# A change to a kernel

A Trainium2 kernel in raw Bass. Each change is traced through the code before it is run; then its result is given, and at the end why.

## The inputs

From the reference program:

~~~python
kernel_name = 'mk_hybrid_d1_jaxref_r8_3f8856'
~~~

The reference program's inputs, by name, type and shape:

~~~text
L0_attn_a_x: float32 [2, 1024, 128]
L0_attn_a_norm_w: float32 [128]
L0_attn_a_in_proj_w: float32 [512, 128]
L0_attn_a_conv_w: float32 [256, 1, 4]
L0_attn_a_conv_b: float32 [256]
L0_attn_a_x_proj_w: float32 [40, 256]
L0_attn_a_dt_proj_w: float32 [256, 8]
L0_attn_a_dt_proj_b: float32 [256]
L0_attn_a_A_log: float32 [256, 16]
L0_attn_a_D: float32 [256]
L0_attn_a_out_proj_w: float32 [128, 256]
L0_attn_b_norm_w: float32 [128]
L0_attn_b_in_proj_w: float32 [772, 128]
L0_attn_b_conv_w: float32 [512, 4]
L0_attn_b_conv_b: float32 [512]
L0_attn_b_dt_bias: float32 [4]
L0_attn_b_A_log: float32 [4]
L0_attn_b_D: float32 [4]
L0_attn_b_ssm_norm_w: float32 [256]
L0_attn_b_out_proj_w: float32 [128, 256]
L0_attn_b_post_norm_w: float32 [128]
L0_attn_b_gate_w: float32 [384, 128]
L0_attn_b_up_w: float32 [384, 128]
L0_attn_b_down_w: float32 [128, 384]
L0_ffn_gate_weight: float32 [8, 128]
L0_ffn_shared_gate_up: float32 [1876, 128]
L0_ffn_shared_down: float32 [128, 938]
L0_ffn_experts_gate_up: float32 [8, 1876, 128]
L0_ffn_experts_down: float32 [8, 128, 938]
~~~

## The kernel

This version passes the check below. Parts that the changes do not touch are left out, as marked.

~~~python
import itertools
from contextlib import ExitStack
import numpy as np
import concourse.bass as bass
from concourse import mybir
F32 = mybir.dt.float32
F32R = mybir.dt.float32r
I32 = mybir.dt.int32
ALU = mybir.AluOpType
ACT = mybir.ActivationFunctionType
AX = mybir.AxisListType
P = 128
BATCH, SEQ = 2, 1024
T = BATCH * SEQ
# ... lines 15 to 23 left out
EXPERTS = 8
# ... lines 25 to 31 left out
TT = T // P
TILES = NI + 1
RING = 3
GATHERS = 8
SLOT_TILES = (TOP * T + EXPERTS * (P - 1)) // P
# ... lines 37 to 39 left out
NFC = EXPERTS + TT + SLOT_TILES + EXPERTS - 1 + SLOT_TILES + 2 + P
# ... lines 41 to 58 left out
def load_stage(k, d):
# ... lines 60 to 68 left out
    k.x_loaded = [k.sem(f"x_loaded{c}") for c in range(NCH)]
# ... lines 70 to 73 left out
    k.places = k.sb("places", [P, TOP * TT + SLOT_TILES])
    k.cent = k.sb("cent", [P, P])
    k.one = k.sb("one", [P, P])
    k.w_gate = k.sb("w_gate", [P, EXPERTS])
# ... lines 78 to 82 left out
    k.outputs_sent = k.sem("outputs_sent")
    k.gathered = [k.sem(f"gathered{b}") for b in range(GATHERS)]
# ... lines 85 to 87 left out
    with nc.Block() as block:
        @block.sync
        def _(sp):
            for c in range(NCH):
                sp.dma_start(k.x[:, cols(c)], d["xT"][:, cols(c)]).then_inc(k.x_loaded[c], 16)
# ... lines 93 to 214 left out
def mixer_a_stage(k, d):
# ... lines 216 to 231 left out
    RING = 4
# ... lines 233 to 251 left out
    c_sb = sb("c_sb", [P, RING, CH])
# ... lines 253 to 263 left out
    c_loaded = [sem(f"c_loaded{i}") for i in range(RING)]
    b_loaded = [sem(f"b_loaded{i}") for i in range(2)]
    fed_by_pool = sem("fed_by_pool")
    norm = Norm(k, "na", sem, sq_at=lambda c: delta[:, 0, cols(c)], joint_at=lambda c: du[:, 0, cols(c)],
                plain_at=lambda c: du[:, 1, cols(c)],
                place=lambda c: xp[:, c // 2, PADC + (c % 2) * CH:PADC + (c % 2 + 1) * CH], small=k.eps[:, 1:2],
                loaded=k.x_loaded)
# ... lines 271 to 276 left out
    with stage, nc.Block() as block:
        @block.sync
        def _(sp):
# ... lines 280 to 287 left out
            for g in range(NCH):
# ... lines 289 to 291 left out
                for n in range(NST):
                    m = g * NST + n
                    if m >= RING:
                        sp.wait_ge(hc_ready, (m - RING + 1) * FT)
                    sp.dma_start(c_sb[:, m % RING, :], c_rows[NST + n:NST + n + 1, cols(g)].partition_broadcast(P))\
                        .then_inc(c_loaded[m % RING], 16)
# ... lines 298 to 655 left out
        def _(pool):
# ... lines 657 to 680 left out
            def half_sequence(g):
                for s in range(STEPS):
# ... lines 683 to 688 left out
                    if f == 0:
                        pool.wait_ge(c_loaded[i % RING], (i // RING + 1) * 16)
                    if m >= WAITING:
                        pool.wait_ge(y_added, m - WAITING + 1)
                    nc.gpsimd.tensor_tensor(hc[:, m % WAITING, :], h[:, s % DEPTH, :], c_sb[:, i % RING, :], ALU.mult)\
# ... lines 694 to 717 left out
def ffn_stage(k, d, which, tag, cleared, ready, out=None, logs=None, following=None):
# ... lines 719 to 726 left out
    raw_ring, ring = k.twin(tag + "_ring", [P, RING, EW], stage)
# ... lines 728 to 735 left out
    table = sb("table", [1, 2 * SLOT_TILES + EXPERTS], I32)
    logit, prob, chosen, rank, spare, place = [sb(n, [P, TT, EXPERTS]) for n in
                                               "logit prob chosen rank spare place".split()]
    hits, hit_place = [sb(n, [P, TOP, TT, EXPERTS]) for n in ("hits", "hit_place")]
    top, den, first_max = [sb(n, [P, TT]) for n in "top den first_max".split()]
    best, weights, slot_f, tiles_below, lane = [sb(n, [P, TOP, TT]) for n in
                                                "best weights slot_f tiles_below lane".split()]
    weight_hi, weight_lo = [sb(n, [P, TOP, TT], F32R) for n in ("weight_hi", "weight_lo")]
    total, upto, keep, more = [sb(n, [P, EXPERTS, TT]) for n in "total upto keep more".split()]
    tiles, tiles_upto = [sb(n, [P, EXPERTS]) for n in ("tiles", "tiles_upto")]
    past = sb("past", [1, SLOT_TILES, EXPERTS - 1])
# ... lines 747 to 752 left out
    PAIRS, SLOTS = TOP * TT, SLOT_TILES + 1
    spots = ring[:, RING - 1, 0:3 * PAIRS * SLOTS].rearrange("p (b w j) -> p b w j", b=PAIRS, w=3)
    passed = raw_ring[:, RING - 1, 3 * PAIRS * SLOTS:3 * PAIRS * SLOTS + PAIRS * (SLOTS + 1)]\
# ... lines 756 to 758 left out
    x_loaded = k.gathered
    def gathered(j):
        before = len(range(j % GATHERS, SLOT_TILES, GATHERS))
        return 16 * (j // GATHERS + 1 + which * before)
    w_loaded = sems(" ".join(f"w_loaded{b}" for b in range(RING)))
    out_loaded = sems(" ".join(f"out_loaded{g}" for g in range(NCH)))
    plain_loaded, centred, squared, var_ready, log_done, rstd_ready, normed, x_high, x_low, logits_ready, tokens_turned, \
        tokens_copied, rows_stored, step, exp_ready, chosen_ready, counts_ready, spots_ready, found_ready, \
        source_ready, share_ready, table_ready, w_high, w_ready, g_ready, gu_ready, silu_done, prod_done, high_ready, \
        low_ready, summed, x_added, rest_zero, x_turned, xt_high, xt_low, gates_ready, ups_ready, gates_silu, \
        prods_ready, prods_turned, q_high, q_low, cross_ready, outs_ready, both_ready, tokens_ready, out_added, \
        stored = sems(
            "plain_loaded centred squared var_ready log_done rstd_ready normed x_high x_low logits_ready tokens_turned "
            "tokens_copied rows_stored router_step exp_ready chosen_ready counts_ready spots_ready found_ready "
            "source_ready share_ready table_ready w_high w_ready g_ready gu_ready silu_done prod_done high_ready "
# ... lines 774 to 779 left out
    sent = k.outputs_sent
    sent_before = 16 * SLOT_TILES * which
# ... lines 782 to 791 left out
    VAR = (5, 6, 7, 4) if logs is None else (5, 6, 3, 1)
    def pace(q):
        return 0 if q <= 3 else 5 if q < 9 else 1 if q < PLAIN else 3
    plain_dn = prods[:, 1, :].rearrange("p (i m) -> p i m", i=TILES)
    def split(n):
        return max(0, n - PLAIN)
    L = EXPERTS
    N = TT * EXPERTS
    FOUND = 3 * N
    at = L + TT
    thresholds = k.fc[:, L:at]
    numbers = k.fc[0:1, at:at + SLOT_TILES]
    ring_steps = k.fc[0:1, at + SLOT_TILES:at + SLOT_TILES + EXPERTS - 1]
    at += SLOT_TILES + EXPERTS - 1
    edges = k.fc[:, at:at + SLOTS + 1]
    lane_numbers = k.fc[:, at + SLOTS + 1:]
    def sq(c):
        return norm_sq[:, c // 2, (c % 2) * CH:(c % 2 + 1) * CH]
    def rs(c):
        if c < ready:
            return logs[:, c, :]
        return norm_rs[:, c // 2, (c % 2) * CH:(c % 2 + 1) * CH]
    def gate_at(q, m):
        return prods[0:m, 0, (q % 2) * CH:(q % 2 + 1) * CH]
    def up_at(q, m):
        return ps[0:m, UPS[q % 3], :]
    def p_at(half, q, m):
        n = (q if q < NPRE else q + 2) % 4
        return half[0:m, n // 2, (n % 2) * CH:(n % 2 + 1) * CH]
    def k_of(i):
        return P if i < NI else TAIL
    def wide(v):
        return v[:, :].unsqueeze(2).to_broadcast([P, TT, EXPERTS])
    def down_of(ring, place):
        return ring[:, place, 2 * GW:EW].rearrange("p (i h m) -> p i h m", i=TILES, h=2)
    with stage, nc.Block(no_gpsimd_drain=True) as block:
        @block.sync
        def _(sp):
            def load_expert(n):
                place = (n - 1) % RING
                low, dn, done = raw_ring[:, place, GW:2 * GW], down_of(raw_ring, place), w_loaded[place]
                sp.dma_start(low[:, 0:INTER], d["gu"][n - 1, :, 0:INTER]).then_inc(done, 16)
                sp.dma_start(low[:, INTER:GW], d["gu"][n - 1, :, INTER:GW]).then_inc(done, 16)
                sp.dma_start(dn[:, :, 1, :], d["dn"][n, :, :].rearrange("(i p) m -> p i m", p=P)).then_inc(done, 16)
            sp.dma_start(plain_dn[:, :, :], d["dn"][0, :, :].rearrange("(i p) m -> p i m", p=P)).then_inc(plain_loaded, 16)
            load_expert(1)
            load_expert(2)
            for used in cleared:
                sp.sem_clear(used)
            for c in range(NCH):
                sp.wait_ge(tokens_copied, c + 1)
                for a in range(TOP):
                    r = 1 + a * T + c * CH
                    sp.dma_start(k.xn_rows[r:r + CH, :].rearrange("(t p) m -> p t m", p=P),
                                 tokens[:, 4 * c:4 * c + 4, :]).then_inc(rows_stored, 16)
            sp.wait_ge(found_ready, 1)
            load_expert(3)
            sp.wait_ge(table_ready, 1)
            for n in range(RING + 1, EXPERTS + 1):
                at = 2 * SLOT_TILES + n - RING
                first = sp.value_load(table[0:1, at:at + 1], min_val=1, max_val=SLOT_TILES)
                sp.wait_ge(summed, first + NPRE)
                load_expert(n)
            sp.wait_ge(sent, sent_before + 16 * SLOT_TILES)
            for g in range(NCH):
                for a in range(TOP):
                    r = a * T + g * CH
                    sp.dma_start(both[:, a, 4 * g:4 * g + 4, :],
                                 k.token_rows[r:r + CH, :].rearrange("(t p) m -> p t m", p=P))\
                        .then_inc(out_loaded[g], 16)
            if following is not None:
                sp.dma_start(following.w_in[:, :], d["w_inB"]).then_inc(next_loaded, 16)
                sp.dma_start(following.head_rows[:, :, :].rearrange("p a b -> p (a b)"), d["headsB"].partition_broadcast(P))\
                    .then_inc(next_loaded, 16)
                sp.dma_start(following.w_out[:, :, :], d["w_outB"]).then_inc(next_loaded, 16)
                sp.wait_ge(next_loaded, 48)
            if out is not None:
                for g in range(NCH):
                    sp.wait_ge(out_added, g + 1)
                    sp.dma_start(out[:, cols(g)], k.x[:, cols(g)]).then_inc(stored, 16)
# ... lines 872 to 877 stand in the diff
                raw, raw_dn = raw_ring[:, place, GW:2 * GW], down_of(raw_ring, place)
                pool.wait_ge(w_loaded[place], 48 * ((n - 1) // RING + 1))
                nc.gpsimd.tensor_copy(high, raw).then_inc(w_high, 1)
                nc.gpsimd.tensor_copy(dn[:, :, 0, :], raw_dn[:, :, 1, :]).then_inc(w_high, 1)
                pool.wait_ge(w_high, 2 * n - 1)
                nc.gpsimd.tensor_tensor(low, raw, high.bitcast(F32), ALU.subtract)
                pool.wait_ge(w_high, 2 * n)
                nc.gpsimd.tensor_tensor(dn[:, :, 1, :], raw_dn[:, :, 1, :], dn[:, :, 0, :].bitcast(F32),
                                        ALU.subtract).then_inc(w_ready, 1)
            split_expert(1)
            pool.wait_ge(k.first_row, 16)
            pool.wait_ge(rows_stored, 16 * TOP * NCH)
            pool.wait_ge(source_ready, 1)
# ... lines 891 to 912 stand in the diff
                nc.gpsimd.tensor_tensor(both[:, 0, part, :], both[:, 0, part, :], both[:, 1, part, :], ALU.add)\
                    .then_inc(both_ready, 1)
        @block.tensor
        def _(pe):
            def centre(c):
                nc.tensor.matmul(ps[:, CENT[c], :], k.cent[:, :], k.x[:, cols(c)], start=True, stop=True)\
                    .then_inc(centred, 1)
            def variance(c):
                pe.wait_ge(squared, c - ready + 1)
                nc.tensor.matmul(ps[:, VAR[c], :], k.ones[:, :], sq(c), start=True, stop=True)\
                    .then_inc(var_ready, 1)
            def logits_of(c):
                if c >= done:
                    pe.wait_ge(normed, c + 1 - done)
                for t in range(4 * c, 4 * c + 4):
                    last = nc.tensor.matmul(ps[:, R, t * EXPERTS:(t + 1) * EXPERTS], k.xn[:, t * P:(t + 1) * P],
                                            k.w_gate[:, :], start=True, stop=True)
                last.then_inc(logits_ready, 1)
            def turn_tokens(c):
                if c:
                    pe.wait_ge(tokens_copied, c)
                for t in range(4):
                    last = nc.tensor.transpose(ps[:, XT, t * P:(t + 1) * P],
                                               k.xn[:, (4 * c + t) * P:(4 * c + t + 1) * P], k.eye[:, :])
                last.then_inc(tokens_turned, 1)
            def product(out, w_hi, w_lo, v_hi, v_lo, start, stop):
                nc.tensor.matmul(out, w_hi, v_hi, start=start, stop=False)
                nc.tensor.matmul(out, w_hi, v_lo, start=False, stop=False)
                return nc.tensor.matmul(out, w_lo, v_hi, start=False, stop=stop)
            def gate_up(q):
                c, i = divmod(q, TILES)
                xs = (x_hi[:, cols(c)], x_lo[:, cols(c)])
                pe.wait_ge(x_low, c + 1)
                if logs is None and q == 1:
                    pe.wait_ge(normed, 1)
                if logs is not None and q == 1:
                    pe.wait_ge(log_done, 2)
                if logs is not None and q == 2:
                    pe.wait_ge(normed, NCH)
                if q >= 2:
                    pe.wait_ge(prod_done, q - 1)
                if split(q - 2):
                    pe.wait_ge(low_ready, split(q - 2))
                if q == NPRE:
                    pe.wait_ge(prods_ready, 2 * SLOT_TILES)
                if q == NPRE + 2:
                    pe.wait_ge(outs_ready, SLOT_TILES)
                if i < NI:
                    a = i * P
                    product(ps[:, G + q % 2, :], k.sh_gu[:, 0, a:a + P], k.sh_gu[:, 1, a:a + P], *xs, True, True)\
                        .then_inc(g_ready, 1)
                    a += NI * P
                    product(up_at(q, P), k.sh_gu[:, 0, a:a + P], k.sh_gu[:, 1, a:a + P], *xs, True, True)\
                        .then_inc(gu_ready, 1)
                else:
                    a, m = 2 * NI * P, UT + TAIL
                    product(ps[0:m, G + q % 2, :], k.sh_gu[:, 0, a:a + m], k.sh_gu[:, 1, a:a + m], *xs, True, True)\
                        .then_inc(g_ready, 1)
            def down(q):
                c, i = divmod(q, TILES)
                if q == TILES:
                    pe.wait_ge(tokens_copied, NCH)
                if q == 2 * TILES:
                    pe.wait_ge(x_added, 1)
                if q < PLAIN:
                    pe.wait_ge(prod_done, q + 1)
                    nc.tensor.matmul(ps[:, SUMS[c], :], plain_dn[:, i, :], p_at(norm_sq, q, P),
                                     start=(i == 0), stop=(i == TILES - 1)).then_inc(summed, 1)
                    return
                pe.wait_ge(low_ready, split(q + 1))
                product(ps[:, SUMS[c], :], k.sh_dn[:, i, 0, :], k.sh_dn[:, i, 1, :],
                        p_at(q_hi, q, P), p_at(q_lo, q, P), i == 0, i == TILES - 1).then_inc(summed, 1)
            def count():
                pe.wait_ge(chosen_ready, 1)
                flat = chosen[:, :, :].rearrange("p t e -> p (t e)")
                nc.tensor.matmul(ps[:, R, N:2 * N], k.masks[:, 0, :], flat, start=True, stop=True)
                nc.tensor.matmul(ps[:, R, 2 * N:3 * N], k.one[:, :], flat, start=True, stop=True)\
                    .then_inc(counts_ready, 1)
            def find_tokens():
                pe.wait_ge(spots_ready, 1)
# ... lines 993 to 1006 left out
            def ring_place(j):
                return pe.value_load(table[0:1, SLOT_TILES + j:SLOT_TILES + j + 1], min_val=0, max_val=RING - 1)
# ... lines 1009 to 1023 left out
            def turn_row(j):
                pe.wait_ge(x_loaded[j % GATHERS], gathered(j))
# ... lines 1026 to 1032 left out
            def expert_of(j):
                experts = pe.value_load(table[0:1, j:j + 1], min_val=1, max_val=EXPERTS)
# ... lines 1035 to 1090 left out
            pe.wait_ge(share_ready, 1)
# ... lines 1092 to 1134 left out
        def _(act):
# ... lines 1136 to 1229 left out
            act.wait_ge(share_ready, 1)
# ... lines 1231 to 1267 left out
        def _(dve):
# ... lines 1269 to 1281 left out
            def softmax():
                dve.wait_ge(logits_ready, NCH)
                logits = ps[:, R, 0:N].rearrange("p (t e) -> p t e", e=EXPERTS)
# ... lines 1285 to 1296 left out
            def choose(left, n):
# ... lines 1298 to 1304 left out
                then(nc.vector.tensor_tensor(rank[:, :, :], rank[:, :, :],
                                             k.fc[:, 0:L].unsqueeze(1).to_broadcast([P, TT, EXPERTS]), ALU.mult))
# ... lines 1307 to 1313 left out
            def route():
# ... lines 1315 to 1330 left out
                then(nc.vector.tensor_tensor(weights[:, :, :], best[:, :, :],
                                             den[:, :].unsqueeze(1).to_broadcast([P, TOP, TT]), ALU.mult))
# ... lines 1333 to 1342 left out
                then(nc.vector.tensor_copy(total[:, :, :],
                                           ps[:, R, 2 * N:3 * N].rearrange("p (t e) -> p e t", e=EXPERTS)))
# ... lines 1345 to 1351 left out
                then(nc.vector.tensor_tensor(more[:, :, :], upto[:, :, TT - 1:TT].to_broadcast([P, EXPERTS, TT]),
                                             thresholds.unsqueeze(1).to_broadcast([P, EXPERTS, TT]), ALU.is_gt))
# ... lines 1354 to 1356 left out
                then(nc.vector.tensor_tensor(place[:, :, :], ps[:, R, N:2 * N].rearrange("p (t e) -> p t e", e=EXPERTS),
# ... lines 1358 to 1360 left out
                then(nc.vector.tensor_tensor_scan(tiles_upto[:, :], k.one[:, 0:EXPERTS], tiles[:, :], 0.0,
# ... lines 1362 to 1368 left out
                then(nc.vector.scalar_tensor_tensor(out=upto[:, :, :],
                                                    in0=tiles[:, :].unsqueeze(2).to_broadcast([P, EXPERTS, TT]),
# ... lines 1371 to 1377 left out
                then(nc.vector.tensor_tensor(hit_place[:, :, :, :], hits[:, :, :, :],
                                             place[:, :, :].unsqueeze(1).to_broadcast([P, TOP, TT, EXPERTS]), ALU.mult))
# ... lines 1380 to 1418 left out
            def fill_table():
                shape = [1, SLOT_TILES, EXPERTS - 1]
                then(nc.vector.tensor_tensor(past[:, :, :], numbers.unsqueeze(2).to_broadcast(shape),
                                             tiles[0:1, 1:EXPERTS].unsqueeze(1).to_broadcast(shape), ALU.is_ge))
# ... lines 1423 to 1441 left out
            def find_sources():
# ... lines 1443 to 1451 left out
                nc.vector.tensor_tensor(share[:, :], share[:, :], LO, ALU.add).then_inc(share_ready, 1)
# ... lines 1453 to 1575 left out
def mixer_b_stage(k, d, spent, logs, given):
# ... lines 1577 to 1593 left out
    dt, dt_log, dta, dt_end, e_end = [sb(n, [P, TT, HEADS]) for n in "dt dt_log dta dt_end e_end".split()]
    dta_hi, dta_lo = [sb(n, [P, TT, HEADS], F32R) for n in ("dta_hi", "dta_lo")]
# ... lines 1596 to 1662 left out
    with stage, nc.Block() as block:
# ... lines 1664 to 1670 left out
        def _(pe):
# ... lines 1672 to 1682 left out
            def rotate(n):
# ... lines 1684 to 1691 left out
                if n == NCH:
                    pe.wait_ge(scaled, NCH)
                    for t in range(TT):
# ... lines 1695 to 1706 left out
            def ends():
# ... lines 1708 to 1710 left out
                for i, which in enumerate((one, later)):
                    out = ps[:, M, i * TT * HEADS:(i + 1) * TT * HEADS]
# ... lines 1713 to 1741 left out
            def chunk_outputs(c):
# ... lines 1743 to 1756 left out
                if c == TT - 1:
# ... lines 1758 to 1837 left out
            for c in range(TT):
                if c + 1 < TT:
# ... lines 1840 to 1848 left out
            pe.wait_ge(toks_ready, TT)
# ... lines 1850 to 1872 left out
        def _(act):
# ... lines 1874 to 1982 left out
            nc.scalar.activation(flat(e_end), ps[:, M, 0:TT * HEADS], ACT.Exp).then_inc(ends_done, 1)
            ends = ps[:, M, TT * HEADS:2 * TT * HEADS]
            nc.scalar.activation(ends, ends, ACT.Exp).then_inc(ends_done, 1)
            for c in range(TT):
# ... lines 1987 to 2033 left out
        def _(pool):
# ... lines 2035 to 2069 left out
            for c in range(TT):
                if c + 1 < TT:
# ... lines 2072 to 2086 left out
        def _(dve):
# ... lines 2088 to 2097 left out
            def dt_bias():
                dve.wait_ge(dt_ready, 1)
                nc.vector.tensor_tensor(dt[:, :, :], ps[:, ROT + NCH % 2, 0:TT * HEADS].rearrange("p (t h) -> p t h", h=HEADS),
                                        head_rows[:, 0, :].unsqueeze(1).to_broadcast([P, TT, HEADS]), ALU.add)\
                    .then_inc(dt_step, 1)
            def decays():
# ... lines 2104 to 2110 left out
                nc.vector.tensor_tensor(dta[:, :, :], dt[:, :, :],
                                        neg_a[:, :].unsqueeze(1).to_broadcast([P, TT, HEADS]), ALU.mult)\
# ... lines 2113 to 2211 left out
            nc.vector.tensor_tensor(dt_end[:, :, :].rearrange("p t h -> p (t h)"), dt[:, :, :].rearrange("p t h -> p (t h)"),
                                    ps[:, M, TT * HEADS:2 * TT * HEADS], ALU.mult).then_inc(dt_end_ready, 1)
            dve.wait_ge(dt_end_ready, 1)
            prepare(0)
            for c in range(TT):
                if c + 1 < TT:
# ... lines 2218 to 2265 left out
def layout(i):
# ... lines 2267 to 2300 left out
    m["dn"] = np.zeros((1 + EXPERTS, TILES * P, P), np.float32)
# ... lines 2302 to 2304 left out
    more = np.arange(TT) * P
    more[0] = -1
    place = np.arange(EXPERTS) % RING
    m["fc"] = np.concatenate([np.arange(EXPERTS, 0, -1), more, np.arange(SLOT_TILES), np.diff(place),
                              np.arange(SLOT_TILES + 2) * P, np.arange(P) - P]).astype(np.float32)
    row = np.arange(P)[:, None]
    m["places"] = np.concatenate([1 + np.arange(TOP * TT) * P + row, 1 + TOP * T + np.arange(SLOT_TILES) * P + row],
# ... lines 2312 to 2324 left out
~~~

## The check

Each version is built for the chip and then run in the instruction-level simulator with its race detector on. The run must end, and the outputs must be finite and agree with the reference within bounds. A version can fail by a data race, a semaphore race, a deadlock, NaN or inf, wrong values, a read of memory that it has not written, or a refusal by the build. The simulator fills memory that was never written with NaN and refuses most reads of bytes that still belong to an earlier tile.

## Change 1, to the kernel above

~~~diff
--- before.py
+++ after.py
@@ -872,6 +872,7 @@
                 sp.wait_ge(stored, 16 * NCH)
         @block.gpsimd
         def _(pool):
+            SEND_FIRST, SEND_SECOND = EXPERTS - 4, TT - 2
             def split_expert(n):
                 place = (n - 1) % RING
                 high, low, dn = ring[:, place, 0:GW], ring[:, place, GW:2 * GW], down_of(ring, place)
@@ -891,22 +892,33 @@
             for j in range(SLOT_TILES):
                 if j == 4:
                     split_expert(2)
-                if j == 16:
+                if j == 12:
                     split_expert(3)
-                if j == 28:
+                if j == TT + 4:
                     split_expert(4)
-                if j >= GATHERS:
-                    pool.wait_ge(x_loaded[j % GATHERS], gathered(j - GATHERS))
+                if j == 2 * TT + 3:
+                    split_expert(5)
+                if j >= 4:
+                    pool.wait_ge(x_loaded[(j - 2) % GATHERS], gathered(j - 2))
                 nc.gpsimd.indirect_dma_start(rows[:, j, :], None, k.xn_rows,
                                              bass.IndirectOffsetOnAxis(ap=source[:, j:j + 1], axis=0))\
                     .then_inc(x_loaded[j % GATHERS], 16)
-            for n in range(RING + 2, EXPERTS + 1):
-                split_expert(n)
-            pool.wait_ge(share_ready, 1)
-            for j in range(SLOT_TILES):
+            split_expert(EXPERTS - 2)
+            def send(j, together):
                 pool.wait_ge(outs_ready, j + 1)
+                if j and j % together == 0:
+                    pool.wait_ge(sent, sent_before + 16 * j)
                 nc.gpsimd.indirect_dma_start(k.token_rows, bass.IndirectOffsetOnAxis(ap=back[:, j:j + 1], axis=0),
                                              rows[:, j, :], None).then_inc(sent, 16)
+            pool.wait_ge(share_ready, 1)
+            for j in range(SEND_FIRST):
+                send(j, 1)
+            split_expert(EXPERTS - 1)
+            for j in range(SEND_FIRST, SEND_SECOND):
+                send(j, 1)
+            split_expert(EXPERTS)
+            for j in range(SEND_SECOND, SLOT_TILES):
+                send(j, 2)
             for g in range(NCH):
                 pool.wait_ge(out_loaded[g], 16 * TOP)
                 part = slice(4 * g, 4 * g + 4)
~~~

### Trace

1. Hunks in order.
 - Pool gains `SEND_FIRST, SEND_SECOND = EXPERTS - 4, TT - 2`.
 - In the gather loop, `split_expert(3)` moves from j=16 to 12, `split_expert(4)` from 28 to `TT + 4`, and `split_expert(5)` enters at `2 * TT + 3`. These touch `ring`, `raw_ring`, `w_loaded`, `w_high` and `w_ready`.
 - The gather wait changes from `j >= GATHERS` on gather j-8 to `j >= 4` on gather j-2. This touches `x_loaded[0..7]`.
 - The loop of splits 5..8 goes. Split 6 follows the gathers, split 7 follows the first sends, and split 8 follows the second group.
 - Sends gain a wait on `sent`.

2. Constants. T=2048 and TT=16. The 2 in TOP fits the spans used. SLOT_TILES=(4096+8*127)//128=5112//128=39. RING is 3 in this stage, GATHERS is 8, SEND_FIRST=4, SEND_SECOND=14. Split 4 sits at j=20 and split 5 at j=35, both below 39. Splits run 1,2,3,4,5,6,7,8, each once and ascending, so `pool.wait_ge(w_high, 2 * n - 1)` still counts two increments per expert: for n=5, ten after both copies. The numbering holds.

3. Can split 3 at j=12 overwrite `spots` in ring place 2? Its first access follows `pool.wait_ge(w_loaded[place], 48 * ((n - 1) // RING + 1))`, which is 48. Those 48 come from `load_expert(3)`, issued after `sp.wait_ge(found_ready, 1)`. Pool has also passed `source_ready`. The lines that raise `found_ready` are left out, but the same waits still stand before the first write.

4. Can split 4 at j=20 wait for ever? It needs load 4, which SP issues after `sp.wait_ge(summed, first + NPRE)`, with `first` apparently the tile end of expert 1. One expert takes at most 2048 tokens, or 16 tiles. Gathers 0..19 are issued by then, so tiles 0..15 plus four more are covered. Split 5 needs expert 2 finished: at most 32 tiles, and gathers 0..34 are issued. PE's look-ahead is left out; three tiles beyond the end are covered here.

5. Can the late splits cycle with the sends? `more[0] = -1` compared by `ALU.is_gt` gives every expert at least one tile, so tile j belongs to an expert no greater than j+1.
 - Sends 0..3 need `outs_ready` up to 4, hence experts 1..4; splits 1..6 are done. Two tiles of look-ahead reach expert 6 at most.
 - Sends 4..13 need `outs_ready` 14 before split 8. Expert 8 takes at most 2048 of the 4096 pairs, so experts 1..7 fill at least 16 tiles. Tiles 0..13, and 14 and 15, never need expert 8.
 - Split 7 waits for load 7, which needs expert 4; split 8 needs expert 5. Both have their weights split earlier.
 No cycle appears in the printed lines.

6. Overwriting live weights: split 7 writes place 0, used by expert 4. `w_loaded[0]` reaches 144 only through load 7, which follows `summed` for expert 4. Split 8 on place 1 reads the same way with 144. The bytes are free when written.

7. Sends. At j=1 the wait is sent_before+16 with exactly one send issued. At j=13 it is +208 with 13 issued. At j=14, together=2, it waits for +224 with 14 issued. At j=15 there is no wait, and at j=16 it waits for +256 with 16 issued. At j=38 it waits for +608. SP's final wait is +624. Each wait asks for everything issued before it, so no partial mixture can meet it. With which=1 the base is 624, the prior stage's total. `rows[:, j, :]` is still covered by `outs_ready`.

8. Gather semaphores, by hand with which=0. Gathers 0,1,2,3 are issued without a wait, on semaphores 0..3. At j=4 the wait is on gather 2, at j=5 on 3, at j=6 on 4, at j=7 on 5, at j=8 on gather 6. Gather 8 then increments `x_loaded[0]`. Which Pool wait has seen gather 0 finish? The old line at j=8 was `x_loaded[0] >= 16`. In the new code the index j-2 starts at 2, so gathers 0 and 1 are never waited for before 8 and 9 are issued. The first Pool wait on `x_loaded[0]` is at j=10, for 32.

9. Is it closed another way? PE reads row 0 after `pe.wait_ge(x_loaded[j % GATHERS], gathered(j))`, that is 16. Pool between j=0 and j=8 waits only on split 2's `w_loaded[1]`/`w_high` and on gathers 2..6. Load 2 was issued by SP early and follows no gather. So no printed semaphore tells Pool that gather 0 landed or that PE passed its wait. Increments from gathers 0 and 8 can both be outstanding against PE's threshold of 16; likewise 1 and 9 on `x_loaded[1]`. With which=1, `before` is 5 for both, so the base is 80 and the same pair meets the threshold 96.

10. Does issue order on the Pool queue rescue it? The Trainium skill's DMA page says two in-flight DMAs sharing one semaphore can pass a wait early, and advises one semaphore per in-flight slot. It also says a software-generated DMA posts from all 16 engines, and that each increment is strongly ordered after that engine's earlier writes. By that, a full count from gather 2 would imply gather 0's increments had landed on each engine. So silicon may never show stale data. Whether a race detector credits that ordering is not stated; the explicit edge by semaphore is gone.

11. Later trips: at j=10 gather 8 is awaited and `x_loaded[2]` is reused after gather 2 was awaited at j=4. At j=16 gather 8 was awaited at j=10. At j=38, `x_loaded[6]` had gather 30 awaited at j=32. Only the first two slots are open.

12. Weighing: splits, ring reuse and sends close. The one open place is the reuse of `x_loaded[0]` and `x_loaded[1]` at j=8 and 9, where `if j >= 4` skips gathers 0 and 1. A semaphore race is forecast, with real doubt because strong ordering of the increments may be credited. The matching data race on `rows[:, 0, :]` would come behind it.

Verdict before the run: it fails with a semaphore race (chance of passing: 48 in 100).

### Result

The version passed the check.

## Why change 1 passed

A near version failed with a semaphore race:

~~~text
SemaphoreRace: Pool (I-3246) waits for semaphore $108 outputs_sent >= 224, which can be met by Pool (I-3230) (incremented it to 224) and also by Pool (I-3242) (incremented it to 240): on hardware the wait may pass after either.
~~~

From that version to this one:

~~~diff
--- before.py
+++ after.py
@@ -905,8 +905,8 @@
                     .then_inc(x_loaded[j % GATHERS], 16)
             split_expert(EXPERTS - 2)
-            def send(j, lag):
+            def send(j, together):
                 pool.wait_ge(outs_ready, j + 1)
-                if j >= lag:
-                    pool.wait_ge(sent, sent_before + 16 * (j - lag + 1))
+                if j and j % together == 0:
+                    pool.wait_ge(sent, sent_before + 16 * j)
                 nc.gpsimd.indirect_dma_start(k.token_rows, bass.IndirectOffsetOnAxis(ap=back[:, j:j + 1], axis=0),
                                              rows[:, j, :], None).then_inc(sent, 16)
~~~

The easiest place to break is the shared counter `sent`, now waited on between sends. `if j and j % together == 0:` asks for `16 * j`, exactly what the j sends already issued will add, so no later increment is in flight at the wait. At j=14 that is 224 with 14 sends issued; j=15 waits for nothing; j=16 asks for 256.

The near version waited for `16 * (j - lag + 1)`. At j=15 with lag 2 that is 224 while send 14 is also out, which can raise the count to 240. The message's pair, I-3230 and I-3242, are therefore very likely sends 13 and 14. At j=14 its wait for 208 was harmless: Pool had already passed 208 at j=13. The rule comes from the message, and the Trainium skill's DMA page gives the same hazard for two DMAs in flight sharing one semaphore.

The gathers rotate over eight semaphores. The wait on gather 6 at j=8 covers gather 0 likely because, on that page, a GpSimd DMA posts from all 16 engines and each increment follows that engine's earlier writes. The run only shows that no race was reported. The split order and ring reuse hold as traced.

On a chip. No chip run of this version is shown, and a pass in the simulator leaves that open.

The trace in hindsight. Steps 9 and 10 went wrong, and step 12 built on them. Step 9 said no semaphore told Pool that "gather 0 landed", assuming that only a wait on `x_loaded[0]` could order gather 8 after gather 0. Step 10 then derived the opposite from the DMA page: a full count from a later gather implies the earlier gather's increments on every engine. It set that aside with "the explicit edge by semaphore is gone". Applied, it closes the place: Pool waits for gather 2 at j=4, long before gather 8 at j=8, so `x_loaded[0]` already stands at 16 there, and gather 3's wait at j=5 covers `x_loaded[1]` before gather 9. Step 11's "only the first two slots are open" falls with it. That the checker credits this order is likely, inferred from the pass. Step 7's counts recheck correctly and treated the place the near version broke.

To carry over. When a wait is added on a counter shared by several DMAs in flight, check that it asks for the total of all issued so far, or that each increment it leaves uncounted is ordered after those it counts. When rotated semaphores skip a wait, check whether a passed wait on a later DMA of the same GpSimd queue already implies the earlier count.
